# A change to a kernel

A Trainium2 kernel in raw Bass. Each change is traced through the code before it is run; then its result is given, and at the end why.

## The inputs

From the reference program:

~~~python
kernel_name = 'mk_perceiver_d1_seqx_r8_f3d151'
~~~

The reference program's inputs, by name, type and shape:

~~~text
x: float32 [32, 32, 256]
ctx_512: float32 [32, 257, 64]
L0_xattn_Wq: float32 [2048, 256]
L0_xattn_w_kc_q: float32 [16, 128, 192]
L0_xattn_w_kc_kv: float32 [16, 128, 64]
L0_xattn_W_qr: float32 [16, 192, 64]
L0_xattn_W_kr: float32 [16, 64, 64]
L0_xattn_Wo: float32 [256, 2048]
L0_attn_wq_codes: float32 [256, 2048]
L0_attn_wq_scales: float32 [8, 2048]
L0_attn_bq: float32 [2048]
L0_attn_wk_codes: float32 [256, 2048]
L0_attn_wk_scales: float32 [8, 2048]
L0_attn_bk: float32 [2048]
L0_attn_wv_codes: float32 [256, 2048]
L0_attn_wv_scales: float32 [8, 2048]
L0_attn_bv: float32 [2048]
L0_attn_wo_codes: float32 [2048, 256]
L0_attn_wo_scales: float32 [64, 256]
L0_attn_bo: float32 [256]
L0_ffn_router_weight: float32 [64, 256]
L0_ffn_gate_up_proj: float32 [64, 256, 192]
L0_ffn_down_proj: float32 [64, 96, 256]
~~~

## The kernel

This version passes the check below. Parts that the changes do not touch are left out, as marked.

~~~python
import concourse.bass as bass
from concourse import mybir
from contextlib import ExitStack
B, S, D = 32, 32, 256
NL, DC, DQ, R = 257, 64, 192, 64
H, HD = 16, 128
F = H * HD
E, I, TOPK, CAP = 64, 96, 8, 128
P = 128
T = B * S // P
BT = P // S
DCH = D // P
HP = H // 2
# ... lines 14 to 20 left out
YROWS = (T + 1) * P
NY = 4
FC = 2
XS = ["kt1", "kt2", "cT0", "kt3", "cT1", "hT", "kt0", "qa", "qb", "cT2", "cT3", "out"]
XSPLIT = ["kt1", "kt2", "kt3", "kt0", "qa", "qb"]
XNEXT = ("hT", "kt0", "qa", "qb")
X_AT = {2: ["kt1"], 6: ["kt2"], 7: ["cT0"], 8: ["kt3"], 11: ["cT1"], 12: ["hT"], 13: ["kt0"], 14: ["qa"],
        15: ["qb", "cT2"], 19: ["cT3"], 20: ["out"]}
X_LOW_AT = {3: ["kt1"], 7: ["kt2"], 9: ["kt3"], 14: ["kt0"], 15: ["qa"], 16: ["qb"]}
SS = ["hT", "wo", "q0", "q1", "q2", "q3", "k0", "rT", "k1", "k2", "log", "k3", "sc", "v0", "pos", "v1", "v2", "v3",
      "pv0", "pv1", "pv2", "pv3"]
BEFORE = ("wo", "rT", "log", "pos")
BEHIND = {0: ["wo0"], 1: ["wo1"], 2: ["wo2"], 3: ["hT", "wo3"], 4: ["q0"], 5: ["q1"], 6: ["q2", "q3"], 7: ["k0", "rT"],
          8: ["k1", "k2", "log"], 9: ["k3"], 10: ["sc"], 11: ["v0"], 12: ["pos", "v1"], 13: ["v2"], 16: ["v3"],
          17: ["pv0", "pv1"], 18: ["pv2"], 19: ["pv3"]}
# ... lines 36 to 41 stand in the diff
PARTS = 16
FOLD_PARTS = (0, 0, 2, 3)
PART0 = [sum(FOLD_PARTS[:g]) for g in range(GROUPS + 1)]
TILE_PARTS = dict(zip((0, 2, 3, 5, 6, 8, 9, 11, 12, 14, 15), range(PART0[GROUPS], PARTS)))
NPB = 6
BUFFER = [u % 3 for u in range(PART0[GROUPS])]
BUFFER += [(PART0[GROUPS] % 3 + n) % NPB for n in range(PARTS - PART0[GROUPS])]
# ... lines 49 to 56 stand in the diff
          rope_cos, rope_sin, out):
    f32, bf16, f16, u32 = mybir.dt.float32, mybir.dt.bfloat16, mybir.dt.float16, mybir.dt.uint32
    ALU, ACT, AX = mybir.AluOpType, mybir.ActivationFunctionType, mybir.AxisListType
    ctx = ExitStack()
    with ctx:
        def sb(name, shape, dt=f32):
            return ctx.enter_context(nc.sbuf_tensor(name, shape, dt))
        def sem(name):
            return ctx.enter_context(nc.semaphore(name))
        bank = [ctx.enter_context(nc.psum_tensor(f"bank{n}", [P, 512], f32)) for n in range(8)]
# ... lines 67 to 69 left out
        before = sb("before", [P, P], bf16)
# ... lines 71 to 75 left out
        X = sb("X", [P, T, D])
# ... lines 77 to 84 left out
        obias = sb("obias", [P, D])
# ... lines 86 to 91 left out
        KTh = sb("KTh", [P, 2, NL + 1], f16)
# ... lines 93 to 96 left out
        q2 = [qspace[:, n * (BT * HP * S // 2):(n + 1) * (BT * HP * S // 2)].bitcast(f16).rearrange("p (b c s) -> p b c s", b=BT, c=HP)
# ... lines 98 to 107 left out
        st0 = sb("st0", [P, T, 6])
        mv0 = sb("mv0", [P, T, 2])
        rs0 = sb("rs0", [P, 2, T])
# ... lines 111 to 120 left out
        fWq = [cut(GH * D).rearrange("p (h d) -> p h d", h=GH) for _ in range(2)]
        fkq = [cut(GH * DQ).rearrange("p (h d) -> p h d", h=GH) for _ in range(2)]
        fqr = [cut(GH * 2 * R, QC).rearrange("p (h c d) -> p h c d", h=GH, c=2) for _ in range(2)]
        fkr = [cut(GH * R, DC).rearrange("p (h d) -> p h d", h=GH) for _ in range(2)]
        fkv = [cut(GH * DC).rearrange("p (h d) -> p h d", h=GH) for _ in range(2)]
        fWo = [cut(DCH * GH * HD).rearrange("p (c h d) -> p c h d", c=DCH, h=GH) for _ in range(2)]
# ... lines 127 to 141 left out
        sT = cut(H * S).rearrange("p (h t) -> p h t", h=H)
        oh = cut(TOPK * E).rearrange("p (k e) -> p k e", k=TOPK)
        oh2 = cut(TOPK * E).rearrange("p (k e) -> p k e", k=TOPK)
        diag = sb("diag", [P, H, P])
# ... lines 146 to 162 left out
        mask = sb("mask", [P, E], bf16)
        count = sb("count", [P, E], bf16)
# ... lines 165 to 171 left out
        parts = [t.rearrange("p (n f) -> p n f", n=2) for t in (
            ring[:, 0:2048], ring[:, 2048:4096],
            diag[:, :, :].rearrange("p a b -> p (a b)"), space[:, 0:2048], space[:, 2048:4096], space[:, 4096:6144])]
# ... lines 175 to 180 left out
        ysum = Wl[:, :, :].rearrange("p u f -> p (u f)").bitcast(f32)[:, 0:NY * T * D].rearrange("p (y t d) -> p y t d", y=NY, t=T)
# ... lines 182 to 192 left out
        last_in = [sem(f"last_sums_in{n}") for n in range(T // FC)]
# ... lines 194 to 203 left out
        x_link, r_link, n_link, sT_ready, h1_ready, rope_link, roped, scored, maxed, expd, transposed, pt_ready, summed, last_ready, on_ready = (
            sem(n) for n in ("x_link", "r_link", "n_link", "sT_ready", "h1_ready", "rope_link", "roped", "scored", "maxed", "expd", "transposed",
                             "pt_ready", "summed", "last_ready", "on_ready"))
        sf = [sem("s_filled0"), sem("s_filled1")]
        sd = [sem("s_drained0"), sem("s_drained1")]
        s_high, s_link, h2_ready, shifted, s_expd, diag_ready, h3_ready, top_ready, e_ready, mask_ready, slot_ready = (
            sem(n) for n in ("s_high", "s_link", "h2_ready", "shifted", "s_expd", "diag_ready", "h3_ready", "top_ready",
# ... lines 211 to 218 left out
        XBANK = (bank[4], bank[5])
        SBANK = (bank[6], bank[7])
        def xpos(name, i, more=1):
            n, i = XS.index(name), i if name in XNEXT else i + 1
            return n % 2, i * (len(XS) // 2) + n // 2 + more
        def spos(name, j, more=1):
            name = name[:2] if name[:2] == "wo" else name
            n = SS.index(name)
# ... lines 227 to 232 stand in the diff
            e.wait_ge(sems[pos[0]], pos[1] + (FREE if sems in (xd, sd) else 0))
        def part_of(w, u):
            return w[:, u // 2, 1024 * (u % 2):1024 * (u % 2) + 1024]
        def q_halves(name, parity, half, src):
            a = 4 * (name == "qb")
            dst = q2[parity][DC * half:DC * half + DC, :, a:a + 4, :].rearrange("p b c s -> p c b s")
            return dst, src[DC * parity:DC * parity + DC, :].rearrange("p (c b s) -> p c b s", c=4, b=BT)
        @block.sync
        def _(e):
            def load_fold_first(g):
                half = g % 2
                hs = slice(g * GH, g * GH + GH)
                fs = slice(g * GH * HD, (g + 1) * GH * HD)
# ... lines 246 to 255 left out
            def load_fold_rest(g):
                half = g % 2
                hs = slice(g * GH, g * GH + GH)
                fs = slice(g * GH * HD, (g + 1) * GH * HD)
# ... lines 260 to 263 left out
            def load_part(u):
# ... lines 265 to 267 left out
                elif n >= 3:
# ... lines 269 to 276 left out
                else:
                    hs = slice(4 * (u % 4), 4 * (u % 4) + 4)
# ... lines 279 to 284 left out
            def load_context(i):
                bs = bass.ds(i * BT, BT)
# ... lines 287 to 295 left out
            e.dma_start(X[:, :, :], x.rearrange("(t p) d -> p t d", p=P)).then_inc(x_in, 16)
# ... lines 297 to 309 left out
            def load_expert(ex, n):
                e.dma_start(gu[:, n], gup[bass.ds(ex, 1)].rearrange("o (c p) f -> p (o c) f", p=P)).then_inc(ew_in[n], 16)
                e.dma_start(dn[:, n], dnp[bass.ds(ex, 1)].rearrange("o i d -> i (o d)")).then_inc(ew_in[n], 16)
            def load_rows(ex, n):
                e.dma_start(xe[:, n], XE[bass.ds(ex * CAP, CAP), :]).then_inc(xe_in[n], 16)
# ... lines 315 to 330 left out
            e.wait_ge(h3_free, T + FREE)
# ... lines 332 to 338 left out
            for y in range(NY - 1):
                e.wait_ge(ye_out[y], 16 * E // NY)
                e.dma_start(ysum[:, y], Y[y][0:T * P, :].rearrange("(t p) d -> p t d", p=P)).then_inc(sums_in[y], 16)
# ... lines 342 to 345 left out
            for c in range(T // FC):
                e.wait_ge(y_ready, c + 1)
                e.dma_start(out[FC * c * P:FC * (c + 1) * P, :].rearrange("(t p) d -> p t d", p=P),
                            X[:, FC * c:FC * c + FC, :]).then_inc(stored, 16)
            e.wait_ge(stored, 16 * (T // FC))
        @block.gpsimd
        def _(e):
            links = [0]
            def link(ins):
                links[0] += 1
                ins.then_inc(pool_link, 1)
                e.wait_ge(pool_link, links[0])
# ... lines 358 to 365 left out
            e.tensor_scalar(slot0[:, :], iota_e[:, :], float(CAP), float(-NOSLOT), ALU.mult, ALU.add).then_inc(iotas, 1)
# ... lines 367 to 382 left out
            def rope_sums(i, b):
# ... lines 384 to 387 left out
                for d in range(2):
                    e.tensor_tensor(Cr[:, b, :, d, :], C[:, b], Ct[:, b], ALU.add).then_inc(roped, 1)
# ... lines 390 to 436 left out
            e.memset(diag[:, :, :], 0.0).then_inc(zeroed, 1)
            tile(1, None)
            e.wait_ge(zero_out, 16 * (E // 8 + NY))
            for j in range(1, T - 2):
                tile(j + 1, j - 1)
            tile(T - 1, T - 3, last=True)
            scatter(T - 3, (4, 5, 6, 7))
            scattered(T - 3)
            for m in (T - 2, T - 1):
                scatter(m, range(TOPK))
                scattered(m)
            def add_out(j, first):
                for n in range(NB):
# ... lines 450 to 453 left out
                    e.indirect_dma_start(Y[n % NY][:, :], bass.IndirectOffsetOnAxis(ap=etok[:, n % 4:n % 4 + 1], axis=0), ye[:, n % 4], None,
                                         bounds_check=YROWS - 1, oob_is_err=False, compute_op=ALU.add).then_inc(ye_out[n % 4], 16)
# ... lines 456 to 459 left out
        def _(e):
# ... lines 461 to 463 left out
            e.dma_start(obias[:, :], bo.unsqueeze(0).to_broadcast([P, D])).then_inc(obias_in, 16)
# ... lines 465 to 469 left out
            for g in range(GROUPS):
                e.wait_ge(f_b, g + 1)
                for p in range(2):
                    e.copy(fkqT[:, 2 * p:2 * p + 2], bank[p][0:QC, :].rearrange("p (h c d) -> p h c d", h=2, c=2)).then_inc(f_ta, 1)
                for p in range(2):
                    e.copy(fWoT[:, 2 * p:2 * p + 2], bank[5 + p][:, :].rearrange("p (h d) -> p h d", h=2)).then_inc(f_ta, 1)
                e.wait_ge(f_n, g + 1)
                e.copy(N[:, 2 * g:2 * g + 2, :], bank[5][:, :].rearrange("p (c d) -> p c d", c=2)).then_inc(f_na, 1)
                for u in range(PART0[g], PART0[g + 1]):
                    part_high(u)
            def x_use(name, i):
                bk_, need = xpos(name, i)
                src = XBANK[bk_]
                e.wait_ge(xf[bk_], need)
                if name == "hT":
                    dst, s = h1T[:, :, :], src[:, 0:D].rearrange("p (c t) -> p c t", c=DCH)
                elif name in ("qa", "qb"):
                    for n in range(2):
                        dst, s = q_halves(name, n, n, src)
                        ins = e.copy(dst, s)
                    ins.then_inc(x_high, 1)
                    return
                elif name[:2] == "kt":
                    e.copy(KTh[:, int(name[2]) % 2, 0:NL], src[:, 0:NL]).then_inc(x_high, 1)
                    return
                else:
                    b = int(name[2])
                    dst, s = cT[:, :, S * b:S * b + S], src[:, 0:D].rearrange("p (c t) -> p c t", c=HP)
                e.copy(dst, s).then_inc(xd[bk_], 1)
            def exp_row(i, r):
                e.wait_ge(maxed, i * ROWS + r + 1)
                if r % RB == 0:
# ... lines 502 to 504 left out
                    elif not isinstance(i, int) or i > 0:
                        e.wait_ge(on_ready, i * BT + (b - 1))
                s = r % (2 * RB)
                e.activation(pr[:, s, :], bank[r % 2][:, 0:NL], ACT.Exp, bias=nmax[:, s:s + 1],
                             accum_out=rsum[:, s:s + 1]).then_inc(expd, 1)
            def copy_row(i, r):
                e.wait_ge(transposed, i * ROWS + r + 1)
                if r >= 2:
                    e.wait_ge(summed, i * ROWS + r - 1)
# ... lines 514 to 520 stand in the diff
                elif name == "hT":
                    e.wait_ge(sf[bk_], need)
                    e.copy(h2h, src[:, 0:D].rearrange("p (c t) -> p c t", c=DCH)).then_inc(s_high, 1)
                elif name[0] == "v":
                    e.wait_ge(sf[bk_], need)
                    e.mul(V[:, 512 * int(name[1]):512 * int(name[1]) + 512], src[:, :], 1.0 / WS).then_inc(sd[bk_], 1)
                elif name[:2] == "pv":
                    e.wait_ge(sf[bk_], need)
                    g = int(name[2])
                    e.copy(oTh[:, 4 * g:4 * g + 4, :], src[:, :].rearrange("p (h t) -> p h t", h=4)).then_inc(s_high, 1)
                elif name == "sc":
                    e.wait_ge(shifted, j + 1)
                    e.activation(sS, sS, ACT.Exp, scale=float(HD) ** -0.5).then_inc(s_expd, 1)
                elif name == "log":
# ... lines 535 to 537 left out
            def spread(j, q):
                e.wait_ge(sT_ready, j + 1)
                qs = slice(32 * q, 32 * q + 32)
                e.copy(diag[qs, :, qs], sT[qs]).then_inc(diag_ready, 1)
            def tile(i, j, m, last=False):
                def uses(names):
                    for name in names:
                        t = m if name in BEFORE else j
                        if t is not None:
                            s_use(name, t)
                for r in range(STEPS):
                    if i is not None:
# ... lines 550 to 552 left out
                            exp_row(i, r)
                        for name in X_AT.get(r, ()):
                            if name in XNEXT and not last:
                                x_use(name, i + 1)
                            elif name not in XNEXT and name != "out":
                                x_use(name, i)
                        if isinstance(i, int) and i == 0 and r in TILE_PARTS:
# ... lines 560 to 566 stand in the diff
            e.sem_inc(x_high, XSPLIT.index("kt0"))
            for name in XNEXT:
                x_use(name, 0)
            tile(0, None, None)
            e.wait_ge(zeroed, 2)
            tile(1, 0, None)
            for j in range(1, T - 2):
                tile(j + 1, j, j - 1)
            tile(T - 1, T - 2, T - 3, last=True)
            tile(None, T - 1, T - 2)
            tile(None, None, T - 1)
            def expert_copy(ex, n):
                e.wait_ge(e_t, ex + 1)
                e.copy(xeT[:, n % 2], bank[n % 2][:, 0:D].rearrange("p (c t) -> p c t", c=DCH)).then_inc(e_tc, 1)
            def experts(j, last):
                for n in range(NB):
                    if not (last and n == NB - 1):
                        expert_copy(j * NB + n + 1, n + 1)
                    e.wait_ge(e_gu, j * NB + n + 1)
                    e.activation(sg[:, n % 2], bank[2 + n % 2][0:I, 0:P], ACT.Silu).then_inc(e_silu, 1)
# ... lines 587 to 591 left out
        def _(e):
            e.memset(count[:, :], 0.0).then_inc(zeroed, 1)
            e.wait_ge(rw_t, 1)
            e.tensor_copy(rwT[:, :, :], bank[7][:, 0:DCH * E].rearrange("p (c n) -> p c n", c=DCH)).then_inc(rwT_ready, 1)
            e.tensor_copy(bqk[:, :, :], bank[7][:, P:P + 2 * H].rearrange("p (n h) -> p n h", n=2)).then_inc(rwT_ready, 1)
            e.tensor_copy(bvT[:, :], bank[7][:, P + 2 * H:P + 3 * H]).then_inc(rwT_ready, 1)
            done = {}
            LINKS = {"x": (x_link, XLINKS), "s": (s_link, SLINKS), "r": (r_link, RLINKS), "n": (n_link, 0)}
            def link(ins, which, base):
                done[which] = done.get(which, 0) + 1
                s, n = LINKS[which]
                ins.then_inc(s, 1)
                e.wait_ge(s, base * n + done[which])
            def root_guess(var, y, t, which, base):
                link(e.tensor_scalar(var, var, 1e-5, None, ALU.add), which, base)
                link(e.tensor_scalar(t.bitcast(u32), var.bitcast(u32), 1, None, ALU.logical_shift_right), which, base)
                link(e.tensor_scalar(y.bitcast(u32), t.bitcast(u32), -1.0, float(0x5f3759df), ALU.mult, ALU.add), which, base)
            def root_steps(var, y, t, which, base, steps):
                c = 1.0
                for n in range(NEWTON):
                    if n in steps:
                        link(e.tensor_scalar(t, y, y, var, ALU.mult, ALU.mult), which, base)
                        if n < NEWTON - 1:
                            link(e.scalar_tensor_tensor(y, t, -3.0 * c * c, y, ALU.add, ALU.mult), which, base)
                        else:
                            link(e.tensor_scalar(t, t, -0.5 / c ** 3, 1.5 / c, ALU.mult, ALU.add), which, base)
                            link(e.tensor_tensor(y, t, y, ALU.mult), which, base)
                    c = -2.0 * c ** 3
            def all_stats(half):
                if half == 0:
                    e.wait_ge(x_in, 16)
                    for t in range(T):
                        e.bn_stats(st0[:, t, :], X[:, t, :]).then_inc(n_link, 1)
                    e.wait_ge(n_link, T)
                    for t in range(T):
                        e.bn_aggr(mv0[:, t, :], st0[:, t, :]).then_inc(n_link, 1)
                else:
                    e.wait_ge(n_link, 2 * T)
                    done["n"] = 2 * T
                    var, y, t = mv0[:, :, 1], rs0[:, 0, :], rs0[:, 1, :]
                    root_guess(var, y, t, "n", 0)
                    for _ in range(NEWTON):
                        link(e.tensor_tensor(t, y, y, ALU.mult), "n", 0)
                        link(e.scalar_tensor_tensor(t, t, -0.5, var, ALU.mult, ALU.mult), "n", 0)
                        link(e.scalar_tensor_tensor(y, t, 1.5, y, ALU.add, ALU.mult), "n", 0)
            def part_mul(u):
                e.wait_ge(w_in[BUFFER[u]], 80 * BUFFER[:u + 1].count(BUFFER[u]))
                e.scalar_tensor_tensor(parts[BUFFER[u]][:, 0], parts[BUFFER[u]][:, 0], WS, parts[BUFFER[u]][:, 1], ALU.mult, ALU.mult).then_inc(w_mul, 1)
            def rope_copies(g):
                e.wait_ge(f_a, g + 1)
                for p in range(2):
                    e.tensor_copy(fqrT[:, 2 * p:2 * p + 2], bank[2 + p][0:R, 0:4 * QC].rearrange("p (h c d) -> p h c d", h=2, c=2)).then_inc(f_td, 1)
                e.tensor_copy(fkrT, bank[4][0:R, 0:GH * DC].rearrange("p (h d) -> p h d", h=GH)).then_inc(f_td, 1)
            rope_copies(0)
            for g in range(GROUPS):
                left = list(range(PART0[g], PART0[g + 1]))
                e.wait_ge(f_g, g + 1)
                e.tensor_copy(fG, bank[7][0:QC, :].rearrange("p (h c d) -> p h c d", h=GH, c=2)).then_inc(f_gd, 1)
# ... lines 650 to 654 left out
                e.tensor_copy(fQ, bank[0][:, 0:GH * DC].rearrange("p (h d) -> p h d", h=GH)).then_inc(f_qd, 1)
# ... lines 656 to 658 left out
                e.tensor_copy(M[:, :, GH * DC * g:GH * DC * (g + 1)], bank[7][:, :].rearrange("p (c n) -> p c n", c=DCH)).then_inc(f_md, 1)
# ... lines 660 to 663 left out
            def norm_stats(t, which, base, st, mv):
                src = X[:, bass.ds(t, 1), :].rearrange("p o d -> p (o d)")
                alone(e)
                link(e.bn_stats(st[:, :], src), which, base)
                alone(e)
                link(e.bn_aggr(mv[:, :], st[:, :]), which, base)
# ... lines 670 to 672 left out
            def norm_apply(dst, t, which, base, mv, rs, ready):
                src = X[:, bass.ds(t, 1), :].rearrange("p o d -> p (o d)")
                root_steps(mv[:, 1:2], rs[:, 0:1], rs[:, 1:2], which, base, range(1, NEWTON))
                e.tensor_scalar(dst[:, 0:D], src, mv[:, 0:1], rs[:, 0:1], ALU.subtract, ALU.mult).then_inc(ready, 1)
            def x_low(name, i):
                bk_, need = xpos(name, i)
                src = XBANK[bk_]
                e.wait_ge(x_high, high_count(name, i))
                if name[:2] == "kt":
                    b = int(name[2]) % 2
                    ins = e.tensor_tensor(KTl[:, b, 0:NL], src[:, 0:NL], KTh[:, b, 0:NL], ALU.subtract)
                else:
                    for n in range(2):
                        high, s = q_halves(name, n, n, src)
                        ins = e.tensor_tensor(q_halves(name, n, 1 - n, src)[0], s, high, ALU.subtract)
                ins.then_inc(xd[bk_], 1)
            def max_row(i, r):
                e.wait_ge(scored, i * ROWS + r + 1)
                s = r % (2 * RB)
                e.tensor_reduce(nmax[:, s:s + 1], bank[r % 2][:, 0:NL], AX.X, ALU.max, negate=True).then_inc(maxed, 1)
            def normalise(i, b):
                e.wait_ge(summed, i * ROWS + RB * (b + 1))
                e.wait_ge(last_ready, i * BT + b + 1)
                link(e.tensor_tensor(On[:, b % 2], bank[3][:, 0:RB * DC].rearrange("p (r d) -> p r d", r=RB),
                                     On[:, b % 2], ALU.add), "x", i)
                s = RB * (b % 2)
                link(e.reciprocal(rinv[:, s:s + RB], rsum[:, s:s + RB]), "x", i)
                e.tensor_tensor(On[:, b % 2], On[:, b % 2], rinv[:, s:s + RB].unsqueeze(2).to_broadcast([P, RB, DC]),
                                ALU.mult).then_inc(on_ready, 1)
            def x_out(i):
                bk_, need = xpos("out", i)
                e.wait_ge(xf[bk_], need)
                src = X[:, bass.ds(i, 1), :].rearrange("p o d -> p (o d)")
                e.tensor_tensor(src, src, XBANK[bk_][:, 0:D], ALU.add).then_inc(xd[bk_], 1)
                e.wait_ge(xd[bk_], need + FREE)
                norm_stats(i, "s", i, st1, mv1)
            def softmax_sum(j):
                e.wait_ge(s_expd, j + 1)
                link(e.tensor_reduce(ssum[:, :], sS, AX.X, ALU.add), "s", j)
                link(e.reciprocal(sinv[:, :], ssum[:, :]), "s", j)
            def softmax_end(j):
                link(e.tensor_tensor(sS, sS, sinv[:, :].unsqueeze(2).to_broadcast([P, H, S]), ALU.mult), "s", j)
# ... lines 715 to 721 stand in the diff
                    e.scalar_tensor_tensor((qS, kS)[w][:, 4 * g:4 * g + 4, :], src[:, :].rearrange("p (h t) -> p h t", h=4), 1.0 / WS,
                                           bqk[:, w, 4 * g:4 * g + 4].unsqueeze(2).to_broadcast([P, 4, P]), ALU.mult, ALU.add).then_inc(sd[bk_], 1)
                elif name == "sc":
                    e.wait_ge(sf[bk_], need)
                    s3 = src[:, :].rearrange("p (h t) -> p h t", h=H)
                    link(e.tensor_reduce(smax[:, :], s3, AX.X, ALU.max), "s", j)
                    e.tensor_tensor(sS, s3, smax[:, :].unsqueeze(2).to_broadcast([P, H, S]), ALU.subtract).then_inc(sd[bk_], 1)
                    e.wait_ge(sd[bk_], need + FREE)
                    e.nop().then_inc(shifted, 1)
                elif name == "hT":
                    e.wait_ge(s_high, j * 5 + 1)
                    e.tensor_tensor(h2l, src[:, 0:D].rearrange("p (c t) -> p c t", c=DCH), h2h, ALU.subtract).then_inc(sd[bk_], 1)
                elif name[:2] == "pv":
                    g = int(name[2])
                    e.wait_ge(s_high, j * 5 + g + 2)
                    e.tensor_tensor(oTl[:, 4 * g:4 * g + 4, :], src[:, :].rearrange("p (h t) -> p h t", h=4),
                                    oTh[:, 4 * g:4 * g + 4, :], ALU.subtract).then_inc(sd[bk_], 1)
                elif name == "log":
                    e.wait_ge(sf[bk_], need)
                    e.tensor_copy(lg[:, :], src[:, 0:E]).then_inc(sd[bk_], 1)
                    e.wait_ge(sd[bk_], need + FREE)
                    alone(e)
                    link(e.max(top[:, :], lg[:, :]), "r", j)
                    e.tensor_scalar(ntop[:, :], top[:, 0:1], -1.0, None, ALU.mult).then_inc(top_ready, 1)
                    link(e.max_index(topi[:, :], top[:, :], lg[:, :]), "r", j)
                elif name == "pos":
                    e.wait_ge(sf[bk_], need)
# ... lines 749 to 755 stand in the diff
                                     topf[:, :].unsqueeze(2).to_broadcast([P, TOPK, E]), ALU.is_equal), "r", j)
            def mark(j):
                with nc.allow_low_precision(reason="zeros and ones"):
                    e.tensor_reduce(mask[:, :], oh.rearrange("p k e -> p e k"), AX.X, ALU.add).then_inc(mask_ready, 1)
                e.wait_ge(mask_ready, j + 1)
            def weigh(j):
                e.wait_ge(e_ready, j * 2 + 2)
                link(e.reciprocal(einv[:, :], esum[:, :]), "r", j)
                link(e.tensor_scalar(h3[:, D:D + E], h3[:, D:D + E], einv[:, :], None, ALU.mult), "r", j)
                link(e.tensor_scalar(h3[:, D + E:ROW], h3[:, D + E:ROW], float(P), None, ALU.add), "r", j)
            def place(j):
                link(e.tensor_tensor(oh2, oh, sv2[:, :].unsqueeze(1).to_broadcast([P, TOPK, E]), ALU.mult), "r", j)
                link(e.tensor_reduce(slotf[:, :], oh2, AX.X, ALU.add), "r", j)
# ... lines 769 to 781 stand in the diff
                e.wait_ge(obias_in, 16)
                e.scalar_tensor_tensor(obias[:, :], SBANK[bk_][:, 0:D], 1.0 / WS, obias[:, :], ALU.mult, ALU.add).then_inc(sd[bk_], 1)
                e.wait_ge(sd[bk_], need + FREE)
# ... lines 785 to 790 stand in the diff
                                ALU.subtract, ALU.mult).then_inc(h1_ready, 1)
            def tile(i, j, m, last=False):
                done.clear()
                def uses(names):
                    for name in names:
                        t = m if name in BEFORE else j
                        if t is not None and name[:2] != "wo":
                            s_use(name, t)
                for r in range(STEPS):
                    if i is not None:
# ... lines 801 to 804 left out
                        for name in X_LOW_AT.get(r, ()):
                            if name not in XNEXT:
                                x_low(name, i)
                            elif not last:
                                x_low(name, i + 1)
                        if r == 8 and not last:
                            next_h1(i + 1)
                        if isinstance(i, int) and i == 0 and r in TILE_PARTS:
                            part_mul(TILE_PARTS[r])
                    if j is not None and r == 0:
                        x_out(j)
                        norm_root("s", j, mv1, rs1)
                    if j is not None and r == 1:
# ... lines 818 to 842 stand in the diff
            e.sem_inc(h3_free, FREE)
            e.wait_ge(iotas, 2)
            e.wait_ge(rwT_ready, 3)
            e.tensor_copy(bvh[:, :], bvT[:, :]).then_inc(bv_split, 1)
            e.wait_ge(bv_split, 1)
            e.tensor_tensor(bvl[:, :], bvT[:, :], bvh[:, :], ALU.subtract).then_inc(bv_split, 1)
            next_h1(0)
# ... lines 850 to 854 left out
            e.tensor_scalar(h3[:, D + E:ROW], h3[:, D + E:ROW], float(-(B * S + P)), None, ALU.add).then_inc(zeroed, 1)
            e.wait_ge(zeroed, 3)
            for j in range(1, T - 2):
                tile(j + 1, j, j - 1)
            tile(T - 1, T - 2, T - 3, last=True)
            tile(None, T - 1, T - 2)
            tile(None, None, T - 1)
            def experts(j, first):
                for n in range(NB):
                    e.wait_ge(e_silu, j * NB + n + 1)
                    e.tensor_tensor(hh[:, n % 2], sg[:, n % 2], bank[2 + n % 2][0:I, P:2 * P], ALU.mult).then_inc(e_h, 1)
# ... lines 866 to 871 left out
            def weighted(m, ex):
                e.tensor_copy(etok[:, m % 4:m % 4 + 1], xe[:, m, D + E:ROW])
                e.tensor_scalar(ye[:, m % 4], bank[4 + m % 2][:, 0:D], xe[:, m, bass.ds(ex + D, 1)], None, ALU.mult).then_inc(e_ye, 1)
# ... lines 875 to 880 left out
            for y in range(NY - 1):
                e.wait_ge(sums_in[y], 16)
                e.tensor_tensor(X[:, :, :], X[:, :, :], ysum[:, y], ALU.add).then_inc(y_link, 1)
                e.wait_ge(y_link, y + 1)
            for c in range(T // FC):
                cs = slice(FC * c, FC * c + FC)
                e.wait_ge(last_in[c], 16)
                e.tensor_tensor(X[:, cs, :], X[:, cs, :], ysum[:, NY - 1, cs, :], ALU.add).then_inc(y_ready, 1)
        @block.tensor
        def _(e):
            for s in (xd[0], xd[1], sd[0], sd[1]):
# ... lines 892 to 894 left out
            for c in range(DCH):
                ins = e.transpose(bank[7][:, c * E:(c + 1) * E], rwr[:, c * P:(c + 1) * P], ident[0:E, 0:E])
            e.wait_ge(bias_in, 48)
            e.transpose(bank[7][:, P:P + 3 * H], brows, ident[0:3 * H, 0:3 * H]).then_inc(rw_t, 1)
            e.wait_ge(rwT_ready, 3)
            def rope_transposes(g):
# ... lines 901 to 903 left out
                for h in range(GH):
                    for c in range(2):
                        e.transpose(bank[2 + h // 2][0:R, (2 * (h % 2) + c) * QC:(2 * (h % 2) + c + 1) * QC], fqr[g % 2][:, h, c, :], ident[0:QC, 0:QC])
                    ins = e.transpose(bank[4][0:R, h * DC:(h + 1) * DC], fkr[g % 2][:, h, :], ident[0:DC, 0:DC])
                ins.then_inc(f_a, 1)
            def transposes(g):
# ... lines 910 to 913 left out
                for h in range(GH):
                    p, o = h // 2, 256 * (h % 2)
                    for c in range(2):
                        e.transpose(bank[p][0:QC, o + c * P:o + (c + 1) * P], fkq[g % 2][:, h, c * QC:(c + 1) * QC], ident[:, :])
                        ins = e.transpose(bank[5 + p][:, o + c * P:o + (c + 1) * P], fWo[g % 2][:, c, h, :], ident[:, :])
# ... lines 919 to 921 left out
            for g in range(GROUPS):
# ... lines 923 to 933 left out
                for h in range(GH):
                    for c in range(2):
                        ins = e.matmul(bank[0][:, h * DC:(h + 1) * DC], fkqT[:, h, c, :], fG[:, h, c, :], start=c == 0, stop=c == 1)
                ins.then_inc(f_q, 1)
                e.wait_ge(rest_in[g % 2], 32 * (g // 2) + 32)
                for h in range(GH):
                    q = DC * (h % 2)
                    ins = e.matmul(bank[5][q:q + DC, (h // 2) * D:(h // 2 + 1) * D], fkv[g % 2][:, h, :], fWoT[:, h, :], start=True, stop=True)
                ins.then_inc(f_n, 1)
                e.wait_ge(f_qd, g + 1)
                for h in range(GH):
                    for c in range(DCH):
                        ins = e.matmul(bank[7][:, c * 256 + h * DC:c * 256 + (h + 1) * DC], fWq[g % 2][:, h, c * P:(c + 1) * P], fQ[:, h, :], start=True, stop=True)
# ... lines 947 to 951 left out
            def split(dst, terms, first=True, last=True):
                for n, (ah, al, bh, bl) in enumerate(terms):
                    e.matmul(dst, ah, bh, start=first and n == 0, stop=False)
                    e.matmul(dst, ah, bl, start=False, stop=False)
                    ins = e.matmul(dst, al, bh, start=False, stop=last and n == len(terms) - 1)
                return ins
            def x_use(name, i):
                bk_, need = xpos(name, i)
                dst = XBANK[bk_]
                e.wait_ge(xd[bk_], need - 1 + FREE)
                if name == "hT":
                    e.wait_ge(h1_ready, i + 1)
                    for c in range(DCH):
                        ins = e.transpose(dst[:, c * P:(c + 1) * P], h1[:, c * P:(c + 1) * P], ident[:, :])
                elif name in ("qa", "qb"):
                    wait_pos(e, xd, xpos("hT", i))
                    for n in range(4):
                        c = n + 4 * (name == "qb")
                        for k in range(DCH):
                            ins = e.matmul(dst[:, n * P:(n + 1) * P], M[:, k, c * P:(c + 1) * P], h1T[:, k, :], start=k == 0, stop=k == DCH - 1)
                elif name[:2] == "kt":
                    b = int(name[2])
                    e.wait_ge(roped, i * (2 * BT) + 2 * b + 2)
                    for c in range(3):
                        ins = e.transpose(dst[:, c * P:(c + 1) * P], Cr[:, b, c].rearrange("p t d -> p (t d)"), ident[:, :])
                elif name[:2] == "cT":
                    b = int(name[2])
                    e.wait_ge(on_ready, i * BT + b + 1)
                    for g in range(2):
                        ins = e.transpose(dst[:, g * P:(g + 1) * P], On[:, b % 2, 2 * g:2 * g + 2, :].rearrange("p r d -> p (r d)"), ident[:, :])
                else:
                    wait_pos(e, xd, xpos("cT3", i))
                    for c in range(HP):
                        ins = e.matmul(dst[:, 0:D], cT[:, c, :], N[:, c, :], start=c == 0, stop=c == HP - 1)
                ins.then_inc(xf[bk_], 1)
            def score_row(i, r):
# ... lines 988 to 993 left out
                Q = q2[r % 2][:, b, 4 * g:4 * g + 4, :].rearrange("p c s -> p (c s)")
                e.matmul(bank[r % 2][:, 0:NL], Q, KTh[:, b % 2, 0:NL], start=True, stop=False)
                e.matmul(bank[r % 2][:, 0:NL], Q, KTl[:, b % 2, 0:NL], start=False, stop=True).then_inc(scored, 1)
            def transpose_row(i, r):
                e.wait_ge(expd, i * ROWS + r + 1)
                e.wait_ge(pt_ready, i * ROWS + r)
                for c in range(2):
                    ins = e.transpose(bank[2][:, c * P:(c + 1) * P], pr[:, r % (2 * RB), c * P:(c + 1) * P], ident[:, :])
                ins.then_inc(transposed, 1)
            def sum_row(i, r):
                b = r // RB
                e.wait_ge(pt_ready, i * ROWS + r + 1)
                if r % RB == 0 and i * BT + b >= 1:
                    e.wait_ge(x_link, 2 * (i * BT + b) - 1)
                o = DC * (r % RB)
                for c in range(2):
                    ins = e.matmul(bank[3][:, o:o + DC], pT[:, r % 2, c, :], Cr[:, b, c, 0, :], start=c == 0, stop=c == 1)
# ... lines 1011 to 1018 stand in the diff
                    src = h2 if name == "hT" else h3
                    for c in range(DCH):
                        ins = e.transpose(dst[:, c * P:(c + 1) * P], src[:, c * P:(c + 1) * P], ident[:, :])
                elif name[0] in "qk":
                    wait_pos(e, sd, spos("hT", j))
                    w = 2 * (name[0] == "k")
                    for n in range(4):
                        h = 4 * int(name[1]) + n
                        ins = split(dst[:, n * P:(n + 1) * P], [(Wh[:, w + k, h * HD:(h + 1) * HD], Wl[:, w + k, h * HD:(h + 1) * HD],
                                                                 h2h[:, k, :], h2l[:, k, :]) for k in range(DCH)])
                elif name == "sc":
                    wait_pos(e, sd, spos("k3", j))
                    for h in range(H):
                        for q in range(4):
                            qs = slice(32 * q, 32 * q + 32)
                            ins = e.matmul(dst[qs, h * S:(h + 1) * S], qS[:, h, qs], kS[:, h, qs], start=True, stop=True, tile_position=(0, 32 * q))
                elif name[0] == "v":
                    o = 512 * int(name[1])
                    ins = split(dst[:, :], [(h2h[:, k, :], h2l[:, k, :], Wh[:, 4 + k, o:o + 512], Wl[:, 4 + k, o:o + 512])
                                            for k in range(DCH)])
                elif name[:2] == "pv":
                    e.wait_ge(diag_ready, j * 4 + 4)
                    wait_pos(e, sd, spos("v3", j))
                    for n in range(4):
# ... lines 1043 to 1049 stand in the diff
                                               Wl[:, 6 + h // 8, (h % 8) * D:(h % 8 + 1) * D]) for h in range(a, a + 4)],
                                first=a == 0, last=a == 12)
                elif name == "log":
                    wait_pos(e, sd, spos("rT", j))
                    for k in range(DCH):
                        ins = e.matmul(dst[:, 0:E], h3T[:, k, :], rwT[:, k, :], start=k == 0, stop=k == DCH - 1)
                elif name == "pos":
                    e.wait_ge(mask_ready, j + 1)
                    e.matmul(dst[:, 0:E], before[:, :], mask[:, :], start=True, stop=False)
# ... lines 1059 to 1064 stand in the diff
                if name == "wo0":
                    e.wait_ge(sd[bk_], need - 1 + FREE)
                    e.wait_ge(w_done, PARTS)
                    e.wait_ge(bv_split, 2)
                a = 4 * int(name[2])
                ins = split(dst[:, 0:D], [(bvh[:, h:h + 1].to_broadcast([P, P]), bvl[:, h:h + 1].to_broadcast([P, P]),
                                           Wh[:, 6 + h // 8, (h % 8) * D:(h % 8 + 1) * D],
                                           Wl[:, 6 + h // 8, (h % 8) * D:(h % 8 + 1) * D]) for h in range(a, a + 4)],
                            first=a == 0, last=a == 12)
                if name == "wo3":
                    ins.then_inc(sf[bk_], 1)
            def skip(name, j):
                bk_, need = spos(name, j)
                e.wait_ge(sd[bk_], need - 1 + FREE)
                e.sem_inc(sf[bk_], 1)
                e.sem_inc(sd[bk_], 1)
# ... lines 1081 to 1085 left out
            def tile(i, j, m, last=False):
                def uses(names):
                    for name in names:
                        t = m if name[:2] == "wo" or name in BEFORE else j
                        if t is not None:
                            s_use(name, t)
                        elif name[:2] == "wo" and isinstance(j, int) and j == 0:
                            obias_sum(name)
                        elif name not in ("wo0", "wo1", "wo2") and (j is not None or m is not None):
                            skip(name, m + 1 if j is None else j - 1)
                for r in range(STEPS):
                    if i is not None:
# ... lines 1098 to 1101 left out
                        if 3 <= r <= ROWS + 2:
                            sum_row(i, r - 3)
                        for name in X_AT.get(r, ()):
                            if name not in XNEXT:
                                x_use(name, i)
                            elif not last:
# ... lines 1108 to 1114 stand in the diff
            tile(1, 0, None)
            for j in range(1, T - 2):
                tile(j + 1, j, j - 1)
            tile(T - 1, T - 2, T - 3, last=True)
            tile(None, T - 1, T - 2)
            tile(None, None, T - 1)
            def expert_t(j, n):
                e.wait_ge(xe_in[n], j * 16 + 16)
                for c in range(DCH):
                    ins = e.transpose(bank[n % 2][:, c * P:(c + 1) * P], xe[:, n, c * P:(c + 1) * P], ident[:, :])
                ins.then_inc(e_t, 1)
            def expert_gate_up(j, n):
                e.wait_ge(ew_in[n], j * 32 + 32)
                e.wait_ge(e_tc, j * NB + n + 1)
                for half in range(2):
                    for c in range(DCH):
                        ins = e.matmul(bank[2 + n % 2][0:I, half * P:(half + 1) * P], gu[:, n, c, half * I:(half + 1) * I], xeT[:, n % 2, c, :],
                                       start=c == 0, stop=c == DCH - 1)
                ins.then_inc(e_gu, 1)
            def expert_down(j, n, before_that):
                e.wait_ge(e_h, before_that + 1)
                if not isinstance(before_that, int) or before_that >= 2:
                    e.wait_ge(e_ye, before_that - 1)
                e.matmul(bank[4 + n % 2][:, 0:D], hh[:, n % 2], dn[:, n], start=True, stop=True).then_inc(e_dn, 1)
            def experts(j, first, last):
                for n in range(NB):
                    if n < NB - 1:
                        expert_t(j, n + 1)
                    elif not last:
# ... lines 1144 to 1185 left out
~~~

## The check

Each version is built for the chip and then run in the instruction-level simulator with its race detector on. The run must end, and the outputs must be finite and agree with the reference within bounds. A version can fail by a data race, a semaphore race, a deadlock, NaN or inf, wrong values, a read of memory that it has not written, or a refusal by the build. The simulator fills memory that was never written with NaN and refuses most reads of bytes that still belong to an earlier tile.

## Change 1, to the kernel above

~~~diff
--- before.py
+++ after.py
@@ -36,6 +36,7 @@
 ACT_BEHIND = {3: ["hT"], 7: ["rT"], 9: ["log"], 11: ["sc", "v0"], 12: ["v1"], 13: ["v2"], 16: ["v3"],
               17: ["pv0", "pv1"], 18: ["pv2"], 19: ["pv3"]}
 DVE_BEHIND = {**BEHIND, 17: ["pv0"], 18: ["pv1", "pv2"]}
+FILL_AT = {3: 28, 8: 16, 12: 110}
 SPREAD_AT = {13: 0, 14: 1, 15: 2, 16: 3}
 WS = 16.0
 STEPS = ROWS + 5
@@ -49,8 +50,8 @@
 NEWTON = 3
 NLINKS = 6 + 2 * NEWTON
 XLINKS = 2 * BT
-SLINKS = NLINKS + 4
-RLINKS = NLINKS + 12
+SLINKS = NLINKS + 5
+RLINKS = NLINKS + 11
 NB = 8
 FREE = 1
 def build(nc, x, ctx_in, Wq, kcq, kckv, Wqr, Wkr, Wo_x, codes, scales, bq, bk, bv, bo, rw, gup, dnp,
@@ -227,6 +228,15 @@
             if name in BEFORE:
                 j = j + 1
             return n % 2, j * (len(SS) // 2) + n // 2 + more
+        LAST_BANK = {**{f"{w}{n}": n for w in "qk" for n in range(4)}, **{f"pv{n}": n for n in range(4)},
+                     "v0": 4, "v1": 5, "v2": 4, "v3": 5, "wo": 4}
+        LAST_USER = {"k0": "q0", "k1": "q1", "k3": "q3", "v3": "v1", "log": "hT"}
+        LAST_FREE = ("q0", "q1", "q2", "q3", "v0", "v1", "pv0", "pv1", "pv2", "pv3")
+        def sbank(name, j):
+            name = name[:2] if name[:2] == "wo" else name
+            if isinstance(j, int) and j == T - 1 and name in LAST_BANK:
+                return bank[LAST_BANK[name]]
+            return SBANK[SS.index(name) % 2]
         def high_count(name, i):
             return (i if name in XNEXT else i + 1) * len(XSPLIT) + XSPLIT.index(name) + 1
         def wait_pos(e, sems, pos):
@@ -514,7 +524,7 @@
                 e.copy(pT[:, r % 2], bank[2][:, 0:2 * P].rearrange("p (c t) -> p c t", c=2)).then_inc(pt_ready, 1)
             def s_use(name, j):
                 bk_, need = spos(name, j)
-                src = SBANK[bk_]
+                src = sbank(name, j)
                 if name == "rT":
                     e.wait_ge(sf[bk_], need)
                     e.copy(h3T, src[:, 0:D].rearrange("p (c t) -> p c t", c=DCH)).then_inc(sd[bk_], 1)
@@ -560,7 +570,7 @@
                             part_high(TILE_PARTS[r])
                     if r == 13:
                         uses(ACT_BEHIND[r])
-                    if j is not None and r in SPREAD_AT:
+                    if j is not None and r in SPREAD_AT and (i is not None or SPREAD_AT[r] < 2):
                         spread(j, SPREAD_AT[r])
                     if r != 13:
                         uses(ACT_BEHIND.get(r, ()))
@@ -715,7 +725,7 @@
                 e.transpose(sT, sS).then_inc(sT_ready, 1)
             def s_use(name, j):
                 bk_, need = spos(name, j)
-                src = SBANK[bk_]
+                src = sbank(name, j)
                 if name[0] in "qk":
                     e.wait_ge(sf[bk_], need)
                     g, w = int(name[1]), int(name[0] == "k")
@@ -749,7 +759,8 @@
                     link(e.tensor_tensor(sv[:, :], src[:, 0:E], slot0[:, :], ALU.add), "r", j)
                     e.scalar_tensor_tensor(sv2[:, :], src[:, 0:E], float(CAP), sv[:, :], ALU.is_lt, ALU.mult).then_inc(sd[bk_], 1)
                     e.wait_ge(sd[bk_], need + FREE)
-                    link(e.tensor_tensor(count[:, :], count[:, :], mask[:, :], ALU.add), "r", j)
+            def counted(j):
+                link(e.tensor_tensor(count[:, :], count[:, :], mask[:, :], ALU.add), "r", j)
             def chosen(j):
                 link(e.tensor_copy(topf[:, :], topi[:, :]), "r", j)
                 link(e.tensor_tensor(oh, iota_e[:, :].unsqueeze(1).to_broadcast([P, TOPK, E]),
@@ -769,13 +780,16 @@
                 e.tensor_scalar(slot[:, :], slotf[:, :], float(NOSLOT), None, ALU.add).then_inc(slot_ready, 1)
             def self_out(j):
                 bk_, need = spos("wo", j)
-                src = SBANK[bk_]
+                src = sbank("wo", j)
                 e.wait_ge(sf[bk_], need)
                 src2 = X[:, bass.ds(j, 1), :].rearrange("p o d -> p (o d)")
                 e.scalar_tensor_tensor(src2, src[:, 0:D], 1.0 / WS, src2, ALU.mult, ALU.add).then_inc(sd[bk_], 1)
                 e.wait_ge(sd[bk_], need + FREE)
-                link(e.tensor_tensor(src2, src2, obias[:, :], ALU.add), "r", j)
                 norm_stats(j, "r", j, st2, mv2)
+            def add_obias(j):
+                src2 = X[:, bass.ds(j, 1), :].rearrange("p o d -> p (o d)")
+                e.wait_ge(h2_ready, j + 1)
+                link(e.tensor_tensor(src2, src2, obias[:, :], ALU.add), "s", j)
             def obias_out():
                 bk_, need = spos("wo", -1)
                 e.wait_ge(sf[bk_], need)
@@ -785,6 +799,10 @@
             def self_out_norm(j):
                 e.wait_ge(h3_free, j + FREE)
                 norm_apply(h3, j, "r", j, mv2, rs2, h3_ready)
+            def spread(j, q):
+                e.wait_ge(sT_ready, j + 1)
+                qs = slice(32 * q, 32 * q + 32)
+                e.tensor_copy(diag[qs, :, qs], sT[qs]).then_inc(diag_ready, 1)
             def next_h1(i):
                 e.tensor_scalar(h1[:, :], X[:, bass.ds(i, 1), :].rearrange("p o d -> p (o d)"),
                                 mv0[:, bass.ds(i, 1), 0:1].rearrange("p o d -> p (o d)"), rs0[:, 0, bass.ds(i, 1)],
@@ -818,25 +836,40 @@
                         norm_apply(h2, j, "s", j, mv1, rs1, h2_ready)
                     if isinstance(j, int) and j == 0 and r == 4:
                         obias_out()
+                    if j is not None and r == 5:
+                        add_obias(j)
                     if m is not None and r == 4:
                         self_out(m)
                     if m is not None and r == 5:
                         norm_root("r", m, mv2, rs2)
                     if m is not None and r == 6:
                         self_out_norm(m)
-                    if m is not None and r == 11:
+                    if m is not None and r == 11 and i is not None:
                         mark(m)
                     uses(DVE_BEHIND.get(r, ()))
-                    if j is not None and r == 12:
+                    if i is None and j is not None and r == 12:
                         softmax_sum(j)
-                    if j is not None and r == 13:
+                        softmax_end(j)
+                        for q in (2, 3):
+                            spread(j, q)
+                    if i is None and m is not None and r == 12:
+                        weigh(m)
+                    if m is not None and r == 12 and i is not None:
+                        counted(m)
+                    if i is not None and j is not None and r == 12:
+                        softmax_sum(j)
+                    if i is not None and j is not None and r == 13:
                         softmax_end(j)
                     if m is not None and r == 9:
                         chosen(m)
-                    if m is not None and r == 14:
+                        if i is None:
+                            mark(m)
+                    if m is not None and r == 14 and i is not None:
                         weigh(m)
                     if m is not None and r == 15:
                         place(m)
+                        if i is None:
+                            counted(m)
                 assert i is None or done["x"] == XLINKS, done
                 assert j is None or done["s"] == SLINKS, done
                 assert m is None or done["r"] == RLINKS, done
@@ -1011,8 +1044,20 @@
                 ins.then_inc(summed, 1)
             def s_use(name, j):
                 bk_, need = spos(name, j)
-                dst = SBANK[bk_]
-                if name not in ("wo1", "wo2", "wo3"):
+                dst = sbank(name, j)
+                last = isinstance(j, int) and j == T - 1
+                if name == "log" and isinstance(j, int) and j == T - 2:
+                    wait_pos(e, sd, spos("hT", j + 1))
+                elif last and name in LAST_USER and name != "log":
+                    wait_pos(e, sd, spos(LAST_USER[name], j))
+                elif last and name in LAST_FREE:
+                    pass
+                elif last and name == "v2":
+                    wait_pos(e, sd, spos("v0", j))
+                    wait_pos(e, sd, spos("pos", j - 1))
+                elif last and name[:2] == "wo":
+                    wait_pos(e, sd, spos("pv" + name[2], j))
+                elif name not in ("wo1", "wo2", "wo3"):
                     e.wait_ge(sd[bk_], need - 1 + FREE)
                 if name in ("hT", "rT"):
                     e.wait_ge(h2_ready if name == "hT" else h3_ready, j + 1)
@@ -1043,7 +1088,7 @@
                         h = 4 * int(name[2]) + n
                         ins = e.matmul(dst[:, n * P:(n + 1) * P], V[:, h * HD:(h + 1) * HD], diag[:, h, :], start=True, stop=True)
                 elif name[:2] == "wo":
-                    if name == "wo0":
+                    if name == "wo0" and not last:
                         wait_pos(e, sd, spos("pv3", j))
                     a = 4 * int(name[2])
                     ins = split(dst[:, 0:D], [(oTh[:, h, :], oTl[:, h, :], Wh[:, 6 + h // 8, (h % 8) * D:(h % 8 + 1) * D],
@@ -1059,6 +1104,9 @@
                     ins = e.matmul(dst[:, 0:E], ones16[:, :], count[:, :], start=False, stop=True)
                 if name not in ("wo0", "wo1", "wo2"):
                     ins.then_inc(sf[bk_], 1)
+            def fill(n):
+                for _ in range(n):
+                    e.matmul(bank[3][:, 0:256], KTh[:, 0, 0:P], KTh[:, 1, 0:256], start=True, stop=True)
             def obias_sum(name):
                 bk_, need = spos("wo", -1)
                 dst = SBANK[bk_]
@@ -1108,7 +1156,11 @@
                                 x_use(name, i + 1)
                             else:
                                 x_skip(name, i + 1)
+                    if i is None and j is not None and r == 17:
+                        fill(8)
                     uses(BEHIND.get(r, ()))
+                    if i is None and j is None and r in FILL_AT:
+                        fill(FILL_AT[r])
             for name in XS:
                 (x_use(name, 0) if name in XNEXT else x_skip(name, -1))
             tile(0, None, None)
~~~

### Trace

1. Hunks in order.
 - `FILL_AT` is new. `SLINKS` rises by 1 and `RLINKS` falls by 1.
 - `sbank` maps the last tile's (j = T-1 = 7) q, k, v, pv and wo to banks 0 to 5; other names keep banks 6 and 7.
 - ACT: `src = sbank`; spreads 2 and 3 are dropped when `i is None`.
 - DVE: `sbank`; `counted` is split from "pos"; `add_obias` moves to the s chain at r 5; DVE `spread` is new; mark, weigh, softmax_end and counted move when `i is None`.
 - PE: new waits for the last tile, and `fill` matmuls into `bank[3]`.

2. Values: B*S = 1024, so T = 8, BT = 4, ROWS = 16 (r runs over STEPS = ROWS + 5 = 21), D = 256. The tail is `tile(None, 7, 6)` and then `tile(None, None, 7)`. `T - 1` is a Python int, like the values of `for j in range(1, T - 2)`, so `isinstance(j, int)` holds for the last tile.

3. Link counts. For s, SLINKS gains `add_obias`, one link per tile with j. It runs at r 5 with base j, after x_out (r 0) and the h2 norm (r 3), and before the softmax. For r, the obias link is gone and `counted` remains a link, hence 11. `mark` uses mask_ready. In every branch weigh, place, counted and chosen each run once: with `i is None`, chosen and mark at 9, weigh at 12, place and counted at 15. The asserts therefore close. Inside a tile, `link` waits for base*n + done in program order on one engine, so order does not change the values.

4. Does `add_obias` change the values? X receives attention output, then h2 is formed, then obias is added, and at the next tile's r 4 `self_out` adds wo/16. norm_stats then sees X + obias + wo, the same sum. `e.wait_ge(h2_ready, j + 1)` covers norm_apply's read of X. For j = 0, `obias_out` runs at r 4 and waits on its sd, so obias is complete at r 5. obias_out uses `spos("wo", -1)` and `SBANK[bk_]`, matching `obias_sum`. Before the change obias was first used in tile(1..)'s successor, so this is earlier, but still after r 4. Both r 4 and r 5 are on DVE in that order.

5. `counted` against PE's "pos" matmul, which reads count and mask. In the old code it followed the sd wait of pos. Now for steady tiles it runs at r 12 after `uses(DVE_BEHIND[12])`, which includes "pos" for m, whose sf wait covers PE's read. With `i is None` it runs at r 15, after pos at 12. In `tile(None,None,7)` pos also runs at 12. mark(m+1) overwrites mask later on the same DVE, after counted's link.

6. `mark` at r 9 after `chosen`: it needs oh, and chosen's second link waits. chosen needs topi from "log", which DVE_BEHIND[8] runs earlier. weigh at 12 waits `e_ready >= j*2+2`; ACT produces e_ready in "log" at r 9 from top_ready, with no dependence on weigh. The order is sound. In the tile(None,7,6) r 12 order: pos and v1 (DVE does pos), softmax_sum, softmax_end, spread 2 and 3, weigh.

7. diag_ready counts 4 increments per tile: with `i is None`, ACT does 13 and 14 (q 0, 1) and DVE does 2 and 3. PE waits `j*4+4`, the total of all four, so no intermediate value is waited on. Does the DVE spread write diag while an earlier pv is reading it? Old pv3 of tile 6 read diag; DVE passed sf for pv3 of tile 6 (s_high waits at r 19 of the previous tile). Completed. Does spread need sT? It waits sT_ready; softmax_end's transpose increments that. The partitions of the ACT and DVE parts are disjoint.

8. Sequence semaphores sf and sd for the last tile. SS positions alternate by parity: hT0 wo1 q0:0 q1:1 q2:0 q3:1 k0:0 rT:1 k1:0 k2:1 log:0 k3:1 sc:0 v0:1 pos:0 v1:1 v2:0 v3:1 pv0:0 pv1:1 pv2:0 pv3:1. Now `LAST_FREE` lets PE issue q0 to q3 without waiting for sd. PE increments sf in its own program order and matmuls complete in order, so sf consumers waiting a fixed count remain valid. sd is incremented by consumers, ACT for some and DVE for others. The question is whether one sd parity could be met by increments out of sequence.

9. Parity 0 in position order, with its drainer: hT DVE, q0 DVE, q2 DVE, k0 DVE, k1 DVE, log DVE, sc DVE, pos DVE, v2 ACT, pv0 DVE, pv2 DVE. Parity 1: wo DVE, q1, q3 DVE, rT ACT, k2, k3 DVE, v0 ACT, v1 ACT, v3 ACT, pv1, pv3 DVE. The ACT drains are rT, v0, v1, v2 and v3. In the old chain each sd increment was forced by PE's wait before the next fill on that parity.

10. rT (parity 1) for m = 6 is not in LAST_USER under j = 7: rT's j is 6, so it falls to `need-1+FREE` and waits for q3 drained. k2 at j = 7 is in neither set, so it also takes the default wait, meaning rT drained. k1 default waits k0 drained, as does sc after log.

11. v0 (parity 1, LAST_FREE, BEHIND r 11) issues with no wait on k3's drain. ACT drains v0 at r 11 after sf. sf parity 1 needs v0's own fill, which PE issues after sc (r 10), and sc waits `spos("k3", j)` on sd. So k3 is drained before sc and v0. Closed. v1 is free, ACT order v0 then v1. pos at r 12 takes the default for parity 0: sc drained. v2 waits v0 and pos (parity 0 predecessor), so v2's ACT increment follows pos. v3 waits on v1. pv0 follows v3 via `wait_pos(sd, v3)`, but parity 0's v2 may be undrained when pv0 fills. ACT drains v2 before v3 in its own queue, and v3's drain is awaited, so v2 has completed in that FIFO. Closed.

12. q0..q3 with no sd wait: the DVE drains q0 at r 4, after hT. q0 waits `spos("hT", j)` on parity 0. Parity 1 predecessor is wo of m = 6, drained by DVE self_out at r 4 before q's; DVE order holds. k0 waits q0, while q2's drain is by DVE in order. k1 (bank 1, user q1 parity 1) waits only k0's drain on parity 0; k0 comes after q1 in DVE order. k2 (bank 2, user q2) waits rT; rT's sd count implies q3 and hence q2. k3 waits q3, which is below k2's wait already. Its sd is DVE; rT is ACT, and k2 fills only after rT drained. Closed.

13. The log branch: name log at j = 6 waits hT of 7 on parity 0, skipping k1's drain. log drains by DVE at r 8 in DVE order after k1. Bank 6's last reader is hT of tile 7 (q and k moved to banks 0 to 3), and log also waits rT. sc writes bank 6 after log's drain. Closed. rT uses bank 7, last held by wo of 6, which uses bank 7 since j = 6; q3's drain covers it.

14. Banks 0 to 5 against cross attention's last readers. tile(7,6,5) ended: bank 0/1 rows are read by ACT exp and DVE max, bank 2 by ACT copy_row, bank 3 by DVE normalise, banks 4/5 by x uses. PE's q0 of tile 7 waits hT of 7 drained, which follows h2_ready(7), after x_out(7) on DVE. x_out needs all cT3 and hence all rows exp'd, copied and normalised. "out" is parity 1 of XS (index 11), bank 5, drained by DVE x_out. Bank 4's last is cT3 (index 10), awaited by out. qa, qb and hT for the next tile are skipped. Closed.

15. v0 into bank 4, v1 into bank 5, v2 after v0, v3 after v1. pv0..3 into banks 0..3 after k0..k3: sc required k drained. wo into bank 4: `wait_pos(pv n)`, per wo part on oTh/oTl. Each wo(n) waits pv n drained on sd (pv0/pv2 parity 0, pv1/pv3 parity 1), which follows its own s_high. wo reads bank 4 after v2's drain: v3's wait implies it. wo in tile(None,None,7) has m = 7, so `last` holds, and `self_out` reads the same bank with `sbank("wo", 7)`. sf parity 1 count for wo follows pv3. Closed.

16. `fill(8)` at r 17 of tile(None,7,6) writes `bank[3]` just before `uses(["pv0","pv1"])`. Bank 3's previous user is k3, whose drain sc already awaited; pv3 comes later on PE. KTh[:,1,0:256] is read, last written by ACT, with x reads long past. In the tail tile `FILL_AT` 3, 8 and 12 run after wo0..2 issue; r 3 fill comes after wo3, which waited pv3 drained, so bank 3 is free of DVE and ACT readers. The later rT, log and pos use banks 7 and 6, and experts use banks 0 to 5 and start on PE after the fills. KTh is f16, [128,128] by [128,256], legal. KTh columns 0 to 256 are written (NL = 257), both buffers. A later reuse of KTh by expert buffers is not shown.

17. In tile(None,None,7) skips: rows with t None and m set call `skip(name, 8)`, waiting `sd >= need-1+FREE` with sf and sd incremented by PE. For `skip("hT", 8)` at r 3 parity 0 predecessor is pv2 of 7, drained by DVE. The order with wo0..3 matches BEHIND: hT precedes wo3. wo of 7 has parity 1 after pv3; q1 skip waits wo drained. The counts are unchanged, since every sf and sd increment stays one per name.

18. The riskiest access is the last tile's q, k, v, pv fills with no per-parity sd wait. They close by `wait_pos(e, sd, spos("hT", j))`, the k3 wait in sc and the v3 wait in pv, with the LAST_USER, k2 and v2 waits of steps 10 to 12. A semaphore checker may look at ACT and DVE increments on one sd; each handover between them was followed in steps 11 and 12. The remaining doubt is unseen lines and that checker's strictness; the forecast is that the version passes.

Verdict before the run: it passes the check (chance of passing: 73 in 100).

### Result

The version passed the check.

## Why change 1 passed

A near version failed with a semaphore race:

~~~text
SemaphoreRace: DVE (I-4667) increments semaphore 194:s_drained1 from 82 to 83 and is not ordered after PE (I-10434)'s wait for it >= 82, which can be met by Activation (I-2665) (incremented it to 82) and also by this update: on hardware the wait may pass after either.
~~~

From that version to this one (the hunks that bear on the fault; 3 others are left out):

~~~diff
--- before.py
+++ after.py
@@ -231,5 +231,6 @@
         LAST_BANK = {**{f"{w}{n}": n for w in "qk" for n in range(4)}, **{f"pv{n}": n for n in range(4)},
                      "v0": 4, "v1": 5, "v2": 4, "v3": 5, "wo": 4}
-        LAST_USER = {**{f"k{n}": f"q{n}" for n in range(4)}, "v2": "v0", "v3": "v1", "rT": "wo", "log": "hT"}
+        LAST_USER = {"k0": "q0", "k1": "q1", "k3": "q3", "v3": "v1", "log": "hT"}
+        LAST_FREE = ("q0", "q1", "q2", "q3", "v0", "v1", "pv0", "pv1", "pv2", "pv3")
         def sbank(name, j):
             name = name[:2] if name[:2] == "wo" else name
@@ -1044,12 +1047,13 @@
                 dst = sbank(name, j)
                 last = isinstance(j, int) and j == T - 1
-                if name == "rT" and isinstance(j, int) and j == T - 2:
-                    wait_pos(e, sd, spos("wo", j))
-                elif name == "log" and isinstance(j, int) and j == T - 2:
+                if name == "log" and isinstance(j, int) and j == T - 2:
                     wait_pos(e, sd, spos("hT", j + 1))
-                elif last and name in LAST_USER and name not in ("rT", "log"):
+                elif last and name in LAST_USER and name != "log":
                     wait_pos(e, sd, spos(LAST_USER[name], j))
-                elif last and name in LAST_BANK:
+                elif last and name in LAST_FREE:
                     pass
+                elif last and name == "v2":
+                    wait_pos(e, sd, spos("v0", j))
+                    wait_pos(e, sd, spos("pos", j - 1))
                 elif last and name[:2] == "wo":
                     wait_pos(e, sd, spos("pv" + name[2], j))
~~~

The weakest place is parity 1 of the last tile, where Activation drains rT and DVE drains k2 on the same semaphore. SS puts rT at index 7 and k2 at 9. Draining rT for j = 6 brings `sd[1]` to 7·11 + 3 + 2 = 82, and draining k2 for j = 7 brings it to 83.

PE's log waits `wait_pos(e, sd, spos("rT", j))`, that is >= 82. BEHIND puts k2 ahead of log.

In the near version LAST_USER held k2: q2, so k2 waited only on parity 0. DVE could drain k2 before Activation drained rT, and either increment could meet the wait for 82. The message names exactly these values. I-10434 is likely log's wait and I-4667 k2's drain.

Here k2 is in neither LAST_USER nor LAST_FREE, so `e.wait_ge(sd[bk_], need - 1 + FREE)` waits for 82 before k2 is issued. Its drain to 83 therefore follows rT's.

The added `wait_pos(e, sd, spos("pos", j - 1))` orders Activation's v2 after DVE's pos on parity 0 in the same way (not run alone).

The deciding rule, from the message, is that a wait must not be open to an increment that is ordered neither after it nor after the increments that it counted.

On a chip. No chip run of this version is shown, and a pass in the simulator leaves that open.

The trace in hindsight. Step 10, "meaning rT drained", with steps 11 and 12, decided it, and the pass settles step 18's doubt about the checker's strictness. Step 8 says PE issues q0 to q3 "without waiting for sd", and step 12 opens "with no sd wait"; each still runs `wait_pos(e, sd, spos("hT", j))`, as step 12 goes on to say. Step 15's "wo reads bank 4" is false: the wo matmuls write it and `self_out` reads it. Step 3's "the h2 norm (r 3)" is false: `norm_apply(h2, j, "s", j, mv1, rs1, h2_ready)` stands under `if j is not None and r == 1:`, which still precedes `add_obias` at r 5. Steps 10 and 12 are false on k1: LAST_USER holds k1: q1, so k1 takes no default wait and waits for q1's drain on parity 1, not for k0's on parity 0; DVE makes all of these drains in order, so the conclusion stands. Left-out lines carry step 2's ROWS = 16 and step 6's e_ready.

To carry over. When fills on a shared drain semaphore lose their chained waits, list which engine makes each increment, and check at every change of engine that the later drain is still ordered after the earlier one, or after every wait that counts the earlier one.
